# A change to a kernel

A Trainium2 kernel in raw Bass. Each change is traced through the code before it is run; then its result is given, and at the end why.

## The inputs

From the reference program:

~~~python
kernel_name = 'mk_vit_tower_postln_d4_tok_img256_r4_822c09'
~~~

The reference program's inputs, by name, type and shape:

~~~text
x: float32 [16, 3, 96, 96]
L0_tok_W: float32 [64, 768]
L0_tok_b: float32 [64]
L0_attn_ln_w: float32 [64]
L0_attn_ln_b: float32 [64]
L0_attn_Wu: float32 [64, 128]
L0_attn_bu: float32 [128]
L0_attn_Wv: float32 [64, 128]
L0_attn_bv: float32 [128]
L0_attn_Wbase: float32 [64, 128]
L0_attn_bbase: float32 [128]
L0_attn_q_w: float32 [1, 128]
L0_attn_q_b: float32 [1, 128]
L0_attn_k_w: float32 [1, 128]
L0_attn_k_b: float32 [1, 128]
L0_attn_w_rel: float32 [2047]
L0_attn_Wo: float32 [128, 64]
L0_attn_bo: float32 [64]
L0_ffn_gate_w: float32 [64, 8]
L0_ffn_gate_b: float32 [8]
L0_ffn_w1: float32 [8, 64, 256]
L0_ffn_b1: float32 [8, 256]
L0_ffn_w2: float32 [8, 256, 64]
L0_ffn_b2: float32 [8, 64]
L1_attn_nu_log: float32 [64]
L1_attn_theta_log: float32 [64]
L1_attn_gamma_log: float32 [64]
L1_attn_B_re: float32 [64, 64]
L1_attn_B_im: float32 [64, 64]
L1_attn_C_re: float32 [64, 64]
L1_attn_C_im: float32 [64, 64]
L1_ffn_router_w: float32 [8, 64]
L1_ffn_w1: float32 [8, 64, 64]
L1_ffn_b1: float32 [8, 64]
L1_ffn_w2: float32 [8, 64, 64]
L1_ffn_b2: float32 [8, 64]
L2_attn_Wq: float32 [64, 64]
L2_attn_Wk: float32 [64, 64]
L2_attn_Wv: float32 [64, 64]
L2_attn_Wo: float32 [64, 64]
L2_ffn_gamma: float32 [64]
L2_ffn_beta: float32 [64]
L2_ffn_Wr: float32 [64, 8]
L2_ffn_br: float32 [8]
L2_ffn_W1: float32 [8, 64, 128]
L2_ffn_b1: float32 [8, 128]
L2_ffn_W2: float32 [8, 128, 64]
L2_ffn_b2: float32 [8, 64]
L3_attn_W: float32 [64, 64]
L3_ffn_W1: float32 [64, 256]
L3_ffn_b1: float32 [256]
L3_ffn_Wg: float32 [256, 8]
L3_ffn_bg: float32 [8]
L3_ffn_Wd: float32 [8, 256, 64]
L3_ffn_bd: float32 [8, 64]
~~~

## The kernel

This version passes the check below. Parts that the changes do not touch are left out, as marked.

~~~python
from contextlib import ExitStack
import numpy as np
import concourse.bass as bass
from concourse import mybir
ALU = mybir.AluOpType
ACT = mybir.ActivationFunctionType
AX = mybir.AxisListType.X
F32 = mybir.dt.float32
BF16 = mybir.dt.bfloat16
I32 = mybir.dt.int32
P = 128
IMAGES, SIDE, PATCH, CHANNELS = 16, 96, 16, 3
POS = (SIDE // PATCH) ** 2
TOK = IMAGES * POS
D = 64
HALF = TOK // 2
TT, NT = 96, HALF // 96
PER = IMAGES // 2
IN_K = CHANNELS * PATCH * PATCH // P
E = 8
CAP = -(-5 * TOK // (4 * E))
MPE = 1024
HEADS, DH, TOP = 4, 16, 8
SPAD = 40
QT = 5
FT = 5
NEG = -1.0e30
EPS = 1e-5
FMAX = 3.4028234e38
PI = float(np.pi)
WIDTHS = [
# ... lines 32 to 45 left out
OFF = {}
# ... lines 47 to 50 left out
WCOLS = _at
GROUPS = {"tok": ("tok_w", "gamma_log"), "a0": ("bu", "bo_row"), "f0": ("gate_w", "w1_0"), "f0b": ("w2_0", "w2_0"),
          "cen": ("lru_c1", "b2_2"), "r1": ("lru_b1", "w1_1"), "r2": ("wq2", "w1_2"), "r3": ("W3", "Wd")}
CONST_WIDTHS = [("ident", P), ("ident2", P), ("centre", P), ("mean", 2), ("rope_c", POS), ("rope_s", POS), ("sign", 1),
                ("first", E)]
COFF = {}
# ... lines 57 to 60 left out
CCOLS = _at
BCONST_WIDTHS = [("ones_tri", 2 * TT), ("ident", P), ("id2", D), ("selk", QT * P)]
BOFF = {}
# ... lines 64 to 67 left out
BCOLS = _at
SEL1, SEL2 = 2 * E * P, E * P
SEMS = """tok_w const bconst sels maskk patch0 patch1 patch2 patch3 patch4 patch5
# ... lines 71 to 84 left out
def tower(nc, patches, weights, consts, bconsts, sels, maskk, bias3, scratch, out):
    with ExitStack() as ctx:
        def sb(name, shape, dt=F32):
            return ctx.enter_context(nc.sbuf_tensor(name, shape, dt))
        S = {n: ctx.enter_context(nc.semaphore(n)) for n in SEMS}
        X = sb("patch_sb", [P, IN_K, TOK])
        WT = sb("weights_sb", [P, WCOLS])
        CT = sb("consts_sb", [P, CCOLS])
        BT = sb("bconsts_sb", [P, BCOLS], BF16)
        SL = sb("selectors", [P, SEL1 + SEL2], BF16)
        def w(name, rows=P, r0=0):
            a, b = OFF[name]
            return WT[r0:r0 + rows, a:b]
        def c(name, rows=P, r0=0):
            a, b = COFF[name]
            return CT[r0:r0 + rows, a:b]
        def cb(name, rows=P, r0=0):
            a, b = BOFF[name]
            return BT[r0:r0 + rows, a:b]
        HP = sb("h", [P, HALF])
        XN = sb("xn", [P, HALF])
        XC = sb("centred", [P, HALF])
        SQ = sb("squares", [P, HALF])
        SD = sb("std", [P, 4 * NT])
        WRG, BRC = sb("router2_gamma", [P, 2 * E]), sb("router2_bias", [TT, E])
        RS = sb("rstd", [TT, 4 * NT])
# ... lines 111 to 114 left out
        V = sb("v_sb", [P, 8, P])
        QP, QS, KP, KS = (sb(n, [P, TOK]) for n in ("qp", "qs", "kp", "ks"))
        QF, KF = sb("q_rot", [P, TOK]), sb("k_rot", [P, TOK])
        ST, KT = sb("s_biased", [P, 8, POS]), sb("kernel_T", [P, 8, POS])
        UC = sb("u_ctx", [P, TOK])
# ... lines 120 to 123 left out
        ohb = sb("onehot_bf", [TT, 2 * NT, E], BF16)
        comb = sb("combine", [P, 2 * NT, E])
        comb3 = sb("combine_parts", [TT, 2 * NT, 3 * E], BF16)
        CT3 = sb("combine_parts_T", [P, HALF], BF16)
        CTF = sb("combine_parts_T32", [P, HALF])
        idle_in = sb("idle_operand", [P, 512], BF16)
        RING, GRING = 8, 4
        HR = sb("hidden", [P, RING, 2, HALF])
        HG = sb("hidden_gated", [P, GRING, 2, HALF])
        RY = sb("guard_y", [P, HALF])
# ... lines 134 to 143 left out
        WC, WS = sb("lru_wc", [P, TOK]), sb("lru_ws", [P, TOK])
        QA = sb("q_parts12", [P, QT * P], BF16)
        QB = sb("q_part3_sel", [P, QT * P], BF16)
        q2b = sb("q2_tmp", [D, QT * P], BF16)
        qres = sb("q_rest", [P, QT * P])
        KB = sb("k_parts_img", [P, POS * D], BF16)
        k1f = sb("k_rest", [TT, NT * P])
        kp3 = sb("k_parts_tok", [TT, 3, NT * P], BF16)
        SC = sb("scores", [P, QT, HEADS, SPAD])
        REP = sb("scores_rest", [P, QT, HEADS, SPAD])
        PR = sb("probs", [P, QT, HEADS, 64])
        top = sb("top8", [P, QT, HEADS, 8])
        X1 = X[:, :, :].rearrange("p k t -> p (k t)")
        SE = X1[:, 0:QT * HEADS * SPAD].rearrange("p (j h s) -> p j h s", j=QT, h=HEADS)
        TE = X1[:, QT * HEADS * SPAD:QT * HEADS * (SPAD + 8)].rearrange("p (j h s) -> p j h s", j=QT, h=HEADS)
        d20 = [sb(f"row_stat{i}", [P, QT * HEADS]) for i in range(2)]
        PT = sb("probs_T", [P, 2, QT * P])
        VB = sb("v_blockdiag", [P, 2, IMAGES, 2 * DH])
        CX = sb("ctx2_sb", [P, HALF])
        XT = sb("x3_T", [P, HALF])
        E3 = sb("exp3_sb", [P, 8, POS])
        S3 = sb("s3_sb", [P, 8, POS])
        r3 = [sb(f"row3_{i}", [P, 8]) for i in range(3)]
        ET = sb("probs3_T", [POS, 8, P])
        HB = sb("h_by_image", [POS, PER, P])
        HH = HR[:, 0:2, :, :].rearrange("p c h n -> p c (h n)")
        BR = sb("bias3_rows", [65, E * D])
        BT3, BR3 = sb("bias3_bf", [65, E * D], BF16), sb("bias3_rest", [65, E * D])
        BD3 = sb("bias3_parts", [65, E * D], BF16)
        one3 = sb("ones_bf", [65, P], BF16)
        YM = X[:, :, :].rearrange("p k t -> p (k t)")[:, 0:FT * (E + 1) * D].rearrange("p (i d e) -> p i d e", e=E + 1, d=D)
        LT = sb("logits3_T", [P, P + 64])
        R = sb("residual", [P, FT, D])
        R2, ss = sb("residual_sq", [P, FT, D]), sb("square_sums", [P, FT])
        O = sb("out_sb", [P, FT, D])
        warm = sb("table_warm", [1, 32])
        PS = ctx.enter_context(nc.psum_tensor("ps", [P, 8, 512], F32))
        ZA, ZB, G, YB, MB = 0, 2, 4, 6, 7
        def two(bank, rows=P, r0=0):
            return PS[r0:r0 + rows, bank:bank + 2, 0:HALF]
        def flat2(bank, n, rows=P):
            return PS[0:rows, bank:bank + 2, :].rearrange("p b f -> p (b f)")[:, 0:n]
        def halves(ap):
            return ap.rearrange("p (h n) -> p h n", h=2)
        psY = PS[:, YB, 0:HALF]
        psVar = PS[0:TT, G, 0:2 * NT]
        psBC = PS[:, G + 1, 0:HALF]
        psBC2 = PS[:, G, 0:HALF]
        psL = PS[0:TT, MB, 0:2 * NT * E].rearrange("p (i e) -> p i e", e=E)
        psN = PS[0:TT, MB, 64:64 + 2 * NT * E].rearrange("p (i e) -> p i e", e=E)
        psCT = PS[0:6 * E, MB, 128:128 + HALF // 2].bitcast(BF16)
        def cols(t):
            return slice(t * TT, (t + 1) * TT)
        def rows(h):
            return slice(h * 64, h * 64 + 64)
        def img(b):
            return (b % 2) * 64, b // 2
        FFN = {0: (2 * E, lambda ch: ch // 2), 1: (E // 2, lambda ch: ch), 2: (E, lambda ch: ch)}
        BASE = {0: 0, 1: 2 * E, 2: 2 * E + E // 2}
        GBASE = {0: 0, 1: E, 2: E + E // 2}
        CHUNKS = 2 * E + E // 2 + E
        GATE_AT = {0: [G] * (2 * E - 4) + [ZA] * 2 + [ZB] * 2, 1: [G, ZA, ZB, G], 2: [G, ZA, G, ZB, ZA, G, ZB, ZA]}
        block = ctx.enter_context(nc.Block())
        @block.sync
        def _(sp):
            def load(group, sem):
                a, b = OFF[GROUPS[group][0]][0], OFF[GROUPS[group][1]][1]
                sp.dma_start(WT[:, a:b], weights[:, a:b]).then_inc(S[sem], 16)
            load("tok", "tok_w")
            for k in range(IN_K):
                sp.dma_start(X[:, k, :], patches[k]).then_inc(S[f"patch{k}"], 16)
            sp.dma_start(CT[:, :], consts).then_inc(S["const"], 16)
            load("a0", "w_a0")
            load("cen", "w_cen")
            load("f0", "w_f0")
            sp.dma_start(BT[:, :], bconsts).then_inc(S["bconst"], 16)
            sp.wait_ge(S["rows_zero"], 3)
            sp.dma_start(SL[0:6 * E, :], sels).then_inc(S["sels"], 16)
            load("f0b", "w_f0b")
            load("r1", "w_r1")
            sp.dma_start(KB[112:120, :], maskk).then_inc(S["maskk"], 16)
            sp.wait_ge(S["zero3"], 3)
            sp.dma_start(BR[0:65:32, :], bias3).then_inc(S["bias3"], 16)
            for g in ("r2", "r3"):
                load(g, "w_" + g)
            for part in range(3):
                sp.wait_ge(S["k_parts"], part + 1)
                sp.dma_start(scratch[part].rearrange("(g p) e -> p g e", p=TT),
                             kp3[:, part, :].rearrange("p (g e) -> p g e", e=D)).then_inc(S["k_bounce"], 16)
            sp.wait_ge(S["k_bounce"], 3 * 16)
            sp.dma_start(KB[64:64 + 3 * IMAGES, :],
                         scratch.rearrange("a (b n) e -> (a b) (n e)", b=IMAGES)).then_inc(S["k_bcast"], 16)
            for q in range(FT):
                if q < FT - 1:
                    sp.wait_ge(S["out_act"], q + 1)
                else:
                    sp.wait_ge(S["out_dve"], 1)
                if q == 0:
                    for h in range(2):
                        sp.dma_start(out[h * HALF + 2 * P:(h + 1) * HALF, :], O[32 * h:32 * h + 32, 0, :])\
                            .then_inc(S["stored"], 16)
                else:
                    at = ((q - 1) // 2) * HALF + ((q - 1) % 2) * P
                    sp.dma_start(out[at:at + P, :], O[:, q, :]).then_inc(S["stored"], 16)
            sp.wait_ge(S["stored"], 6 * 16)
        @block.gpsimd
        def _(pool):
            steps = [0]
            def link(ins):
                steps[0] += 1
                ins.then_inc(S["pool_step"], 1)
                pool.wait_ge(S["pool_step"], steps[0])
            def gates32(n):
                pool.wait_ge(S["comb_t"], n + 1)
                pool.tensor_copy(CTF[0:6 * E, :], CT3[0:6 * E, :]).then_inc(S["ctf_ready"], 1)
# ... lines 259 to 300 left out
            pool.tensor_copy(KB[0:64, :].rearrange("p (s e) -> p s e", s=POS),
                             cb("id2", 64).unsqueeze(1).to_broadcast([64, POS, D])).then_inc(S["idrep"], 1)
            pool.wait_ge(S["idrep"], 1)
            pool.tensor_copy(QB[64:120, :], cb("selk", 56, 64)).then_inc(S["idrep"], 1)
# ... lines 305 to 310 left out
            for a, b in cut:
                pool.tensor_tensor(SE[:, a:b, :, :].rearrange("p j h s -> p (j h) s"),
                                   SC[:, a:b, :, :].rearrange("p j h s -> p (j h) s"),
                                   top[:, a:b, :, 0].rearrange("p j h -> p (j h)").unsqueeze(2)
                                   .to_broadcast([P, (b - a) * HEADS, SPAD]), ALU.subtract).then_inc(S["sub2"], 1)
            pool.wait_ge(S["top_sum"], 1)
            for n, (a, b) in enumerate(cut):
# ... lines 318 to 329 left out
            link(pool.tensor_copy(BT3[64:65, :], BR3[64:65, :]))
            pool.tensor_tensor(BD3[64:65, :], BR3[64:65, :], BT3[64:65, :], ALU.subtract).then_inc(S["bias3_split"], 1)
        @block.tensor
        def _(pe):
            mm = pe.matmul
            def idle(n, bank):
                for _ in range(n):
                    mm(PS[:, bank, :], idle_in[:, 0:P], idle_in[:, :], start=True, stop=True)
            def variance(k):
                idle(2, ZA)
                pe.wait_ge(S["sq"], k + 1)
                for t in range(NT):
                    last = mm(psVar[:, 2 * t:2 * t + 2], SQ[:, cols(t)], c("mean"), start=True, stop=True)
                last.then_inc(S["var"], 1)
            def broadcast(dst, at):
                for t in range(NT):
                    for h in range(2):
                        last = mm(dst[rows(h), cols(t)], RS[:, at + 2 * t + h:at + 2 * t + h + 1].to_broadcast([TT, D]),
                                  c("ident", TT)[:, 0:TT], start=True, stop=True)
                last.then_inc(S["bc"], 1)
            def spread(k):
                bank = MB if k == 4 else ZA
                idle(1 if k in (1, 3, 4) else 3, bank)
                pe.wait_ge(S["rs"], k + 1)
                broadcast(psBC, 0)
                idle(2, bank)
            def residual(name, stop=False):
                mm(psY, c(name), HP[:, :], start=True, stop=stop, skip_group_check=True)
            def logits(n, src, weight):
                for t in range(NT):
                    last = mm(PS[0:TT, MB, 2 * E * t:2 * E * (t + 1)], src[:, cols(t)], weight, start=True, stop=True)
                last.then_inc(S["logits"], 1)
            def ffn(n, src):
# ... lines 363 to 366 left out
                def up(ch):
                    z = ZA if ch % 2 == 0 else ZB
                    if ch >= 2:
                        pe.wait_ge(S["act_out"], BASE[n] + ch - 1)
                    for h in range(2):
                        last = mm(PS[:, z + h, 0:HALF], w1[rows(h), ch, :], src[rows(h), :], start=True, stop=True)
                    last.then_inc(S["z_done"], 1)
                def gate(g, bank, after=None):
                    if after is not None:
                        pe.wait_ge(S["gated"], BASE[n] + after + 1)
                    for h in range(2):
                        last = mm(PS[:, bank + h, 0:HALF], sel[:, g, h, :], CT3[:, :], start=True, stop=True)
                    last.then_inc(S["gates"], 1)
                def down(ch):
                    pe.wait_ge(S["gated"], BASE[n] + ch + 1)
                    for h in range(2):
                        last = mm(PS[rows(h), YB, 0:HALF], w2[:, ch, :], HG[:, ch % GRING, h, :],
                                  start=False, stop=(ch == chunks - 1), skip_group_check=True)
                    last.then_inc(S["y_done"], 1)
                def bias2(start):
                    pe.wait_ge(S["ctf_ready"], n + 1)
                    if n == 2:
                        pe.wait_ge(S["hp"], 6)
                    mm(psY, w(f"b2_{n}"), CTF[:, :], start=start, stop=False, skip_group_check=True)
# ... lines 391 to 546 left out
            pe.wait_ge(S["guarded"], 1)
            mm(psY, c("centre"), RY[:, :], start=False, stop=True, skip_group_check=True).then_inc(S["acc"], 1)
            variance(2)
            spread(2)
# ... lines 551 to 601 left out
            for j in range(QT):
                for g in range(j + 1):
# ... lines 604 to 609 left out
                    mm(PS[:, n % 4, 0:keys * D], QB[0:k2, j * P:(j + 1) * P],
                       KB[0:k2, g * 8 * D:(g * 8 + keys) * D], start=False, stop=True).then_inc(S["score_mm"], 1)
                    n += 1
            pe.wait_ge(S["score_red"], n)
# ... lines 614 to 630 left out
            for b8 in range(PER):
                for pair in range(2):
                    for h in range(2):
                        src = PT[:, pair, :].rearrange("p (j h n b) -> p h b j n", j=QT, h=2, b=8)
                        last = mm(PS[h * 64 + pair * 32:h * 64 + pair * 32 + 32, MB, b8 * SPAD:(b8 + 1) * SPAD]
                                  .rearrange("p (j n) -> p j n", j=QT),
                                  VB[:, pair, h * PER + b8, :], src[:, h, b8], start=True, stop=True)
            last.then_inc(S["ctx2_done"], 1)
            idle(2, ZA)
            pe.wait_ge(S["ctx2_ready"], 1)
            mm(psY, w("wo2"), CX[:, :], start=False, stop=True, skip_group_check=True).then_inc(S["acc"], 1)
            variance(5)
            pe.wait_ge(S["wr_gam"], 1)
            pe.wait_ge(S["xc"], 6)
            logits(2, XC, WRG[:, :])
            idle(1, ZA)
            pe.wait_ge(S["rs"], 6)
            broadcast(psBC2, 2 * NT)
            broadcast(psY, 0)
# ... lines 650 to 655 left out
            pe.wait_ge(S["hp"], 7)
            mm(PS[:, ZB, 0:HALF], w("W3"), HP[:, :], start=True, stop=True).then_inc(S["x3_done"], 1)
            for b8 in range(PER):
                last = pe.transpose(PS[0:POS, G + b8 // 4, (b8 % 4) * P:(b8 % 4 + 1) * P],
                                    HP[:, b8 * POS:(b8 + 1) * POS], c("ident"))
            last.then_inc(S["h3_t"], 1)
            residual("ident")
            pe.wait_ge(S["x3_ready"], 1)
            for b8 in range(PER):
                r0 = (b8 % 2) * 64
                for h in range(2):
                    last = mm(PS[r0:r0 + POS, ZA + h, (b8 // 2) * POS:(b8 // 2 + 1) * POS],
                              XT[rows(h), b8 * POS:(b8 + 1) * POS], HP[rows(h), b8 * POS:(b8 + 1) * POS],
                              start=True, stop=True)
            last.then_inc(S["s3_done"], 1)
# ... lines 671 to 674 left out
            for q in range(8):
                last = pe.transpose(z[:, q * P:(q + 1) * P], E3[:, q, :], c("ident"))
            last.then_inc(S["p3_t"], 1)
            idle(4, G)
            pe.wait_ge(S["p3_copied"], 1)
            for b8 in range(PER):
                r0 = (b8 % 2) * 64
                for h in range(2):
                    last = mm(PS[rows(h), YB, b8 * POS:(b8 + 1) * POS], HB[:, b8, rows(h)],
                              ET[:, 4 * h + b8 // 2, r0:r0 + POS], start=False, stop=True, skip_group_check=True)
            last.then_inc(S["acc"], 1)
            variance(7)
            spread(7)
            pe.wait_ge(S["hp"], 8)
            w13 = w("w1_3").rearrange("p (c f) -> p c f", c=2)
            for ch in range(2):
                for h in range(2):
                    last = mm(PS[:, (ZA if ch == 0 else ZB) + h, 0:HALF], w13[rows(h), ch, :], HP[rows(h), :],
                              start=True, stop=True)
                last.then_inc(S["z_done"], 1)
            def n3(q):
                return 64 if q == 0 else P
            def tok3(q, ch):
                return HH[:, ch, 4 * P:TOK] if q == 0 else HH[:, ch, (q - 1) * P:q * P]
            def y3(q):
                return PS[0:n3(q), 4 if q == 0 else q - 1, :]
            for h in range(2):
                mm(PS[32 * h:32 * h + 32, YB, 0:D], HP[:, 2 * P:HALF], c("ident")[:, rows(h)], start=True, stop=True)
            for q in range(1, FT):
                last = mm(PS[:, YB, q * D:(q + 1) * D], HP[:, ((q - 1) % 2) * P:((q - 1) % 2 + 1) * P],
                          c("ident")[:, rows((q - 1) // 2)], start=True, stop=True)
            last.then_inc(S["hres"], 1)
            pe.wait_ge(S["bias3_split"], 1)
            wd = w("Wd").rearrange("p (c f) -> p c f", c=2)
            def bias(q):
                mm(y3(q), one3[:, 0:n3(q)], BD3[:, :], start=True, stop=False, skip_group_check=True)
            def part(q, ch):
                return mm(y3(q), tok3(q, ch), wd[:, ch, :], start=False, stop=(ch == 1), skip_group_check=True)
            def logits_T(ch):
                for q in range(1, FT):
                    mm(PS[32 * (q - 1):32 * (q - 1) + E, MB, 0:P], w("Wg")[:, ch * E:(ch + 1) * E], tok3(q, ch),
                       start=False, stop=(ch == 1), skip_group_check=True)
                return mm(PS[0:E, MB, P:P + 64], w("Wg")[:, ch * E:(ch + 1) * E], tok3(0, ch),
                          start=False, stop=(ch == 1), skip_group_check=True)
            bias(0)
            mm(PS[:, MB, 0:P + 64], idle_in[:, 0:P], idle_in[:, 0:P + 64], start=True, stop=False, skip_group_check=True)
            pe.wait_ge(S["h3_ready"], 2)
            logits_T(0)
            pe.wait_ge(S["h3_ready"], 4)
            logits_T(1).then_inc(S["logits3_T"], 1)
            pe.wait_ge(S["wd_c"], 2)
            part(0, 0)
            pe.wait_ge(S["logits3_in"], 1)
            mm(PS[:, G + 1, E:FT * E].rearrange("p (g e) -> p g e", e=E), LT[:, 0:P],
               c("ident").rearrange("p (g r) -> p g r", r=32)[:, :, 0:E], start=True, stop=True)
            mm(PS[0:64, G + 1, 0:E], LT[:, P:P + 64], c("ident")[:, 0:E], start=True, stop=True)\
                .then_inc(S["logits"], 1)
            part(0, 1).then_inc(S["y3_done"], 1)
            for q in range(1, FT):
                bias(q)
                part(q, 0)
                part(q, 1).then_inc(S["y3_done"], 1)
        @block.scalar
        def _(act):
            steps = [0]
            def link(ins):
                steps[0] += 1
                ins.then_inc(S["act_step"], 1)
                act.wait_ge(S["act_step"], steps[0])
            def square(k, sem, count):
                act.wait_ge(S[sem], count)
                act.activation(SQ[:, :], psY, ACT.Square).then_inc(S["sq"], 1)
                act.wait_ge(S["var"], k + 1)
                if k == 5:
                    act.activation(SD[0:TT, 2 * NT:4 * NT], psVar, ACT.Sqrt, bias=eps[0:TT, 1:2], scale=1.0 + EPS)\
                       .then_inc(S["sd"], 1)
                act.activation(SD[0:TT, 0:2 * NT], psVar, ACT.Sqrt, bias=eps[0:TT, 0:1]).then_inc(S["sd"], 1)
            tables = [0]
            def table(func):
                tables[0] += 1
                act.activation(warm[:, tables[0]:tables[0] + 1], warm[:, 0:1], func)
            def hidden(n, func, chunk):
                for ch in chunk:
                    at = BASE[n] + ch
                    act.wait_ge(S["z_done"], at + 1)
                    if at >= RING:
                        act.wait_ge(S["gated"], at - RING + 1)
                    act.activation(HR[:, at % RING, :, :], two(ZA if ch % 2 == 0 else ZB), func,
                                   bias=w(f"b1_{n}")[:, ch:ch + 1]).then_inc(S["act_out"], 1)
            act.wait_ge(S["tok_w"], 16)
            link(act.activation(par[:, 0:1], w("nu"), ACT.Exp))
# ... lines 766 to 776 left out
            act.wait_ge(S["proj_base"], 1)
            act.activation(halves(B1[:, :]), two(ZA), ACT.Silu, bias=w("bbase")).then_inc(S["silu_base"], 1)
            act.wait_ge(S["proj_base_sw"], 1)
            act.activation(halves(B2[:, :]), two(G), ACT.Silu, bias=w("bbase_sw")).then_inc(S["silu_base"], 1)
            act.wait_ge(S["silu_base"], 2)
            for dst, src, nm_ in ((QP, B1, "q_%s"), (QS, B2, "q_%s_sw"), (KP, B1, "k_%s"), (KS, B2, "k_%s_sw")):
                act.activation(dst[:, :], src[:, :], ACT.Identity, bias=w(nm_ % "b"), scale=w(nm_ % "w"))\
                   .then_inc(S["rope_in"], 1)
            act.wait_ge(S["proj_v"], 1)
            act.activation(V[:, :, :].rearrange("p q e -> p (q e)"), flat2(ZB, 8 * P), ACT.Silu)\
               .then_inc(S["silu_v"], 1)
            act.wait_ge(S["proj_u"], 1)
            act.activation(halves(U[:, :]), two(YB), ACT.Silu, bias=w("bu")).then_inc(S["silu_u"], 1)
            table(ACT.Sqrt)
            square(1, "acc", 2)
            table(ACT.Exp)
            act.wait_ge(S["exp_in"], 1)
            act.activation(ex[0:TT, :, :], t8[0][0:TT, :, :], ACT.Exp).then_inc(S["exp_out"], 1)
            act.wait_ge(S["w_f0"], 16)
# ... lines 796 to 801 left out
            hidden(1, ACT.Gelu, range(1))
            act.wait_ge(S["exp_in"], 2)
            act.activation(m6[2][0:TT, :], m6[1][0:TT, :], ACT.Tanh, scale=0.5).then_inc(S["exp_out"], 1)
            hidden(1, ACT.Gelu, range(1, E // 2))
# ... lines 806 to 809 left out
            for hp in range(2):
                for h in range(2):
                    act.activation(VB[hp * 64:hp * 64 + POS, :, h * PER:(h + 1) * PER, hp * DH:(hp + 1) * DH],
                                   PS[hp * 64:hp * 64 + POS, G + h, 0:256].rearrange("p (b a d) -> p a b d", a=2, d=DH),
                                   ACT.Copy).then_inc(S["v2_ready"], 1)
            act.wait_ge(S["top_in"], 1)
            act.activation(TE[:, :, :, :], TE[:, :, :, :], ACT.Exp).then_inc(S["top_out"], 1)
# ... lines 817 to 820 left out
            act.wait_ge(S["prob2_t"], 2)
            act.activation(PT[:, 1, :], flat2(ZB, QT * P), ACT.Copy).then_inc(S["prob2_copied"], 1)
            act.wait_ge(S["ctx2_done"], 1)
            act.activation(CX[:, :].rearrange("p (b n) -> p b n", n=POS),
                           PS[:, MB, 0:PER * SPAD].rearrange("p (b n) -> p b n", n=SPAD)[:, :, 0:POS],
                           ACT.Copy).then_inc(S["ctx2_ready"], 1)
            square(5, "acc", 5)
            table(ACT.Gelu)
            act.wait_ge(S["w_r2"], 16)
            hidden(2, ACT.Gelu, range(2))
            act.wait_ge(S["exp_in"], 3)
            act.activation(m6[2][0:TT, :], m6[1][0:TT, :], ACT.Tanh, scale=0.5).then_inc(S["exp_out"], 1)
            hidden(2, ACT.Gelu, range(2, E))
# ... lines 834 to 836 left out
            act.wait_ge(S["x3_done"], 1)
            act.activation(XT[:, :], PS[:, ZB, 0:HALF], ACT.Copy).then_inc(S["x3_ready"], 1)
            act.wait_ge(S["h3_t"], 1)
            act.activation(HB[:, :, :].rearrange("p b d -> p (b d)"), flat2(G, PER * P, POS), ACT.Copy)\
               .then_inc(S["h3_copied"], 1)
            act.wait_ge(S["exp3_in"], 1)
            act.activation(E3[:, :, :], S3[:, :, :], ACT.Exp, scale=float(D) ** -0.5).then_inc(S["exp3_out"], 1)
            table(ACT.Sqrt)
            act.wait_ge(S["p3_t"], 1)
            act.activation(ET[:, :, :].rearrange("p q t -> p (q t)"), flat2(ZB, 8 * P, POS), ACT.Copy)\
               .then_inc(S["p3_copied"], 1)
            square(7, "acc", 6)
            table(ACT.Gelu)
            act.wait_ge(S["w_r3"], 16)
            for ch in range(2):
                act.wait_ge(S["z_done"], CHUNKS + ch + 1)
                for dst, a, b in ((HH[:, ch, 0:4 * P], 0, 2 * P), (HH[:, ch, 4 * P:TOK], 2 * P, HALF)):
                    act.activation(halves(dst), two(ZA if ch == 0 else ZB)[:, :, a:b], ACT.Gelu,
                                   bias=w("b1_3")[:, ch:ch + 1]).then_inc(S["h3_ready"], 1)
            act.wait_ge(S["logits3_T"], 1)
            act.activation(LT[:, :], PS[:, MB, 0:P + 64], ACT.Copy).then_inc(S["logits3_in"], 1)
            table(ACT.Exp)
            act.wait_ge(S["exp_in"], 4)
            act.activation(ex[:, 0:FT, :], t8[0][:, 0:FT, :], ACT.Exp).then_inc(S["exp_out"], 1)
            act.wait_ge(S["hres"], 1)
            act.activation(YM[0:64, 0, :, E], PS[0:64, YB, 0:D], ACT.Copy).then_inc(S["hres_in"], 1)
            act.activation(YM[:, 1:FT, :, E], PS[:, YB, D:FT * D].rearrange("p (q d) -> p q d", d=D), ACT.Copy)\
               .then_inc(S["hres_in"], 1)
            table(ACT.Sqrt)
            def squares3(q):
                p = 64 if q == 0 else P
                act.wait_ge(S["tile3"], q + 1)
                act.activation(R2[0:p, q, :], R[0:p, q, :], ACT.Square, accum_out=ss[0:p, q:q + 1]).then_inc(S["ss"], 1)
            def root3(a, b):
                act.wait_ge(S["ss"], b)
                act.activation(SD[:, a:b], ss[:, a:b], ACT.Sqrt, bias=eps[:, 0:1], scale=1.0 / D).then_inc(S["sd"], 1)
            def out3(q):
                p = 64 if q == 0 else P
                act.activation(O[0:p, q, :], R[0:p, q, :], ACT.Copy, scale=m6[5][0:p, q:q + 1]).then_inc(S["out_act"], 1)
            for q in range(3):
                squares3(q)
            root3(0, 3)
            act.wait_ge(S["rs"], 9)
            for q in range(3):
                out3(q)
            squares3(3)
            squares3(4)
            root3(3, FT)
            act.wait_ge(S["rs"], 10)
            out3(3)
        @block.vector
        def _(dve):
            steps = [0]
            def step(ins):
                steps[0] += 1
                ins.then_inc(S["dve_step"], 1)
            def sync():
                dve.wait_ge(S["dve_step"], steps[0])
            def link(ins):
                step(ins)
                sync()
            def centre_rows(a, parts, groups, sem):
                x = WT[0:parts, a:a + groups * D].rearrange("p (g d) -> p g d", d=D)
                link(dve.tensor_reduce(csum[0:parts, 0:groups], x, AX, ALU.add))
                sums = csum[0:parts, 0:groups].unsqueeze(2).to_broadcast([parts, groups, D])
                dve.scalar_tensor_tensor(x, sums, -1.0 / D, x, ALU.mult, ALU.add).then_inc(S[sem], 1)
            def variance(k):
                dve.wait_ge(S["sq"], k + 1)
                dve.tensor_copy(XC[:, :], psY).then_inc(S["xc"], 1)
                dve.wait_ge(S["sd"], k + 1 if k < 5 else k + 2)
                n = 4 * NT if k == 5 else 2 * NT
                dve.reciprocal(RS[:, 0:n], SD[0:TT, 0:n]).then_inc(S["rs"], 1)
            def normalise(k, dst, sem, spread=psBC):
                dve.wait_ge(S["bc"], k + 1 if k < 5 else k + 2)
                dve.tensor_tensor(dst, XC[:, :], spread, ALU.mult).then_inc(S[sem], 1)
            def col(x, p, n):
                return x[0:p, 0:n].unsqueeze(2).to_broadcast([p, n, E])
            def t_(x, p, n):
                return x[0:p, 0:n, :]
            def top_first(dst, score, best, tmp, mxi, p, n):
                link(dve.tensor_tensor(t_(tmp, p, n), t_(score, p, n), col(best, p, n), ALU.is_equal))
                link(dve.tensor_tensor(t_(tmp, p, n), t_(tmp, p, n),
                                       c("first", p).unsqueeze(1).to_broadcast([p, n, E]), ALU.mult))
                link(dve.tensor_reduce(mxi[0:p, 0:n], t_(tmp, p, n), AX, ALU.max))
                link(dve.tensor_tensor(t_(dst, p, n), t_(tmp, p, n), col(mxi, p, n), ALU.is_equal))
            def split_gates(n):
                link(dve.tensor_copy(comb3[:, :, 0:E], comb[0:TT, :, :]))
                link(dve.tensor_tensor(t8[1][0:TT, :, :], comb[0:TT, :, :], comb3[:, :, 0:E], ALU.subtract))
                link(dve.tensor_copy(comb3[:, :, E:2 * E], t8[1][0:TT, :, :]))
                dve.tensor_tensor(comb3[:, :, 2 * E:3 * E], t8[1][0:TT, :, :], comb3[:, :, E:2 * E],
                                  ALU.subtract).then_inc(S["comb_split"], 1)
                dve.wait_ge(S["comb_turned"], n + 1)
                dve.tensor_copy(CT3[0:6 * E, :], psCT).then_inc(S["comb_t"], 1)
                if n == 2:
                    normalise(5, HP[:, :], "hp", psY)
            def top2(n):
                p, k = TT, 2 * NT
                link(dve.tensor_reduce(m6[0][0:p, :], lg[0:p, :, :], AX, ALU.max))
                top_first(t8[2], lg, m6[0], t8[1], m6[3], p, k)
                link(dve.scalar_tensor_tensor(lg[0:p, :, :], t8[2][0:p, :, :], NEG, lg[0:p, :, :], ALU.mult, ALU.add))
                link(dve.tensor_reduce(m6[4][0:p, :], lg[0:p, :, :], AX, ALU.max))
                dve.tensor_tensor(m6[1][0:p, :], m6[4][0:p, :], m6[0][0:p, :], ALU.subtract).then_inc(S["exp_in"], 1)
                top_first(t8[3], lg, m6[4], t8[1], m6[3], p, k)
                dve.wait_ge(S["exp_out"], n + 1)
                step(dve.tensor_scalar(m6[3][0:p, :], m6[2][0:p, :], 0.5, 0.5, ALU.mult, ALU.add))
                link(dve.tensor_scalar(m6[5][0:p, :], m6[2][0:p, :], -0.5, 0.5, ALU.mult, ALU.add))
                step(dve.tensor_tensor(t8[3][0:p, :, :], t8[3][0:p, :, :], col(m6[3], p, k), ALU.mult))
                link(dve.tensor_tensor(t8[2][0:p, :, :], t8[2][0:p, :, :], col(m6[5], p, k), ALU.mult))
                link(dve.tensor_tensor(comb[0:p, :, :], t8[2][0:p, :, :], t8[3][0:p, :, :], ALU.add))
                split_gates(n)
            def gate_hidden(n):
                chunks, gate_of = FFN[n]
                for ch in range(chunks):
                    at = BASE[n] + ch
                    dve.wait_ge(S["act_out"], at + 1)
                    if at >= GRING:
                        dve.wait_ge(S["y_done"], at - GRING + 1)
                    dve.wait_ge(S["gates"], GBASE[n] + gate_of(ch) + 1)
                    dve.tensor_tensor(HG[:, at % GRING, :, :], HR[:, at % RING, :, :], two(GATE_AT[n][ch]), ALU.mult)\
                       .then_inc(S["gated"], 1)
# ... lines 957 to 959 left out
            dve.memset(CTF[:, :], 0.0).then_inc(S["rows_zero"], 1)
            dve.memset(BD3[:, :], 0.0).then_inc(S["zero3"], 1)
            dve.memset(one3[:, :], 1.0).then_inc(S["zero3"], 1)
            dve.memset(BR[:, :], 0.0).then_inc(S["zero3"], 1)
            dve.wait_ge(S["tok_w"], 16)
# ... lines 965 to 980 left out
            def imgs(x):
                return x[:, :].rearrange("p (b n) -> p b n", b=IMAGES)
            def parity(x):
                return x[:, :].rearrange("p (q a n) -> p a q n", a=2, n=POS)
# ... lines 985 to 1012 left out
            def router(n, scaled):
                p, k = TT, 2 * NT
                dve.wait_ge(S["logits"], n + 1)
                if scaled is not None:
                    dve.wait_ge(S["rs"], scaled + 1)
                    link(dve.tensor_tensor(lg[0:p, :, :], psL, col(RS, p, k), ALU.mult))
                if n == 0:
# ... lines 1020 to 1026 left out
            def in_order(x):
                return x.rearrange("p (h t) e -> p h t e", h=2)
            def by_tile(x):
                return x.rearrange("p (t h) e -> p h t e", h=2)
# ... lines 1031 to 1033 left out
            dve.tensor_tensor(t8[0][0:TT, :, :], lg[0:TT, :, :], col(m6[0], TT, 2 * NT), ALU.subtract)\
               .then_inc(S["exp_in"], 1)
            normalise(1, HP[:, :], "hp")
            top_first(t8[2], lg, m6[0], t8[1], m6[1], TT, 2 * NT)
# ... lines 1038 to 1059 left out
            def by_image(ap):
                return ap[:, :].rearrange("p (h b n) -> p h b n", h=2, b=8)
            def over_images(tab):
                return tab[:, :].unsqueeze(1).unsqueeze(1).to_broadcast([P, 2, 8, POS])
# ... lines 1064 to 1077 left out
            dve.wait_ge(S["k_done"], 1)
            dve.wait_ge(S["rs"], 5)
            psK = PS[0:TT, ZA, 0:NT * P].rearrange("p (t h e) -> p h t e", t=NT, h=2)
            def by_half(x):
                return x.rearrange("p (h t e) -> p h t e", h=2, t=NT)
# ... lines 1083 to 1091 left out
            def slots(x, r0=0, n=P):
                return x[r0:r0 + n, :].rearrange("p (j h r) -> p h j r", j=QT, h=2)
# ... lines 1094 to 1103 left out
            dve.wait_ge(S["wr_bet_mm"], 1)
            dve.tensor_tensor(BRC[:, :], PS[0:TT, MB, 0:E], w("br", TT), ALU.add).then_inc(S["wr_bet"], 1)
            dve.wait_ge(S["bias3"], 16)
            b3 = BR[:, :].rearrange("p (d e) -> p d e", e=E)
# ... lines 1108 to 1112 left out
            for j in range(QT):
                for g in range(j + 1):
                    keys = min(8, POS - 8 * g)
                    dve.wait_ge(S["score_mm"], n + 1)
                    dve.tensor_reduce(SC[:, j, :, 8 * g:8 * g + keys].rearrange("p h s -> p s h"),
                                      PS[:, n % 4, 0:keys * D].rearrange("p (s h d) -> p s h d", h=HEADS, d=DH),
                                      AX, ALU.max).then_inc(S["score_red"], 1)
                    n += 1
            dve.wait_ge(S["score_red"], n)
# ... lines 1122 to 1126 left out
            top20 = top[:, :, :, :].rearrange("p j h s -> p (j h) s")
            dve.tensor_tensor(te20, top20, top20[:, :, 0:1].to_broadcast([P, QT * HEADS, 8]), ALU.subtract)\
               .then_inc(S["top_in"], 1)
            for j in range(QT):
                if j == 2:
                    dve.wait_ge(S["top_out"], 1)
                    link(dve.tensor_reduce(d20[0][:, :], te20, AX, ALU.add))
                    dve.reciprocal(d20[1][:, :], d20[0][:, :]).then_inc(S["top_sum"], 1)
                for h in range(HEADS):
# ... lines 1136 to 1152 left out
            variance(6)
            normalise(6, HP[:, :], "hp")
            dve.wait_ge(S["w_r3"], 16)
            dve.wait_ge(S["bias3_c"], 1)
            wd = w("Wd").rearrange("p (c d e) -> p c d e", c=2, e=E)
            wd_sums = csum[:, E:3 * E].rearrange("p (c e) -> p c e", c=2)
            step(dve.tensor_reduce(wd_sums, w("Wd").rearrange("p (c d e) -> p c e d", c=2, e=E), AX, ALU.add))
            dve.wait_ge(S["s3_done"], 1)
            s3 = PS[:, ZA:ZA + 2, 0:4 * POS].rearrange("p h (q m) -> p h q m", q=4)
            def row3(x):
                return x[:, :].rearrange("p (h q) -> p h q", h=2).unsqueeze(3).to_broadcast([P, 2, 4, POS])
            def by3(x):
                return x[:, :, :].rearrange("p (h q) m -> p h q m", h=2)
            link(dve.tensor_reduce(r3[0][:, :].rearrange("p (h q) -> p h q", h=2), s3, AX, ALU.max))
            dve.tensor_tensor(by3(S3), s3, row3(r3[0]), ALU.subtract).then_inc(S["exp3_in"], 1)
            dve.wait_ge(S["exp3_out"], 1)
            link(dve.tensor_reduce(r3[1][:, :], E3[:, :, :], AX, ALU.add))
            link(dve.reciprocal(r3[2][:, :], r3[1][:, :]))
            dve.tensor_tensor(by3(E3), by3(E3), row3(r3[2]), ALU.mult).then_inc(S["p3_ready"], 1)
            sync()
            for ch in range(2):
                dve.scalar_tensor_tensor(wd[:, ch], wd_sums[:, ch].unsqueeze(1).to_broadcast([P, D, E]), -1.0 / D,
                                         wd[:, ch], ALU.mult, ALU.add).then_inc(S["wd_c"], 1)
            variance(7)
            normalise(7, HP[:, :], "hp")
            dve.wait_ge(S["logits"], 4)
            psL3 = PS[:, G + 1, 0:FT * E].rearrange("p (i e) -> p i e", e=E)
            link(dve.tensor_tensor(lg[:, 0:FT, :], psL3, w("bg").unsqueeze(1).to_broadcast([P, FT, E]), ALU.add))
            link(dve.tensor_reduce(m6[0][:, 0:FT], lg[:, 0:FT, :], AX, ALU.max))
            dve.tensor_tensor(t8[0][:, 0:FT, :], lg[:, 0:FT, :], col(m6[0], P, FT), ALU.subtract).then_inc(S["exp_in"], 1)
            top_first(t8[2], lg, m6[0], t8[1], m6[1], P, FT)
            dve.wait_ge(S["exp_out"], 4)
            link(dve.tensor_reduce(m6[2][:, 0:FT], ex[:, 0:FT, :], AX, ALU.add))
            link(dve.reciprocal(m6[3][:, 0:FT], m6[2][:, 0:FT]))
            dve.tensor_tensor(comb[:, 0:FT, :], t8[2][:, 0:FT, :], col(m6[3], P, FT), ALU.mult).then_inc(S["comb3_done"], 1)
            dve.wait_ge(S["comb3_done"], 1)
            def rows3(q):
                return 64 if q == 0 else P
            def gated3(q):
                p = rows3(q)
                dve.wait_ge(S["y3_done"], q + 1)
                step(dve.tensor_tensor(YM[0:p, q, :, 0:E],
                                       PS[0:p, 4 if q == 0 else q - 1, :].rearrange("p (d e) -> p d e", e=E),
                                       comb[0:p, q, :].unsqueeze(1).to_broadcast([p, D, E]), ALU.mult))
            def summed3(q):
                p = rows3(q)
                dve.wait_ge(S["hres_in"], 1 if q == 0 else 2)
                sync()
                dve.tensor_reduce(R[0:p, q, :], YM[0:p, q, :, :], AX, ALU.add).then_inc(S["tile3"], 1)
            def rstd3(n, a, b):
                dve.wait_ge(S["sd"], 10 + n)
                dve.reciprocal(m6[5][:, a:b], SD[:, a:b]).then_inc(S["rs"], 1)
            for q in range(FT):
                gated3(q)
                if q == FT - 1:
                    rstd3(0, 0, 3)
                summed3(q)
            rstd3(1, 3, FT)
            dve.wait_ge(S["rs"], 10)
            dve.tensor_scalar(O[:, FT - 1, :], R[:, FT - 1, :], m6[5][:, FT - 1:FT], None, ALU.mult)\
               .then_inc(S["out_dve"], 1)
def _constants():
    cst = np.zeros((P, CCOLS), np.float32)
    bcs = np.zeros((P, BCOLS), np.float32)
    def put(dst, off, name, a, r0=0):
        s, e = off[name]
        dst[r0:r0 + a.shape[0], s:e] = a.reshape(a.shape[0], -1)
    eye, eye64 = np.eye(P, dtype=np.float32), np.eye(D, dtype=np.float32)
    put(cst, COFF, "ident", eye)
    put(cst, COFF, "ident2", 2 * eye)
    put(cst, COFF, "centre", eye - np.kron(np.eye(2), np.full((D, D), 1.0 / D)))
    put(cst, COFF, "mean", np.kron(np.eye(2), np.full((D, 1), 1.0 / D)))
    half = P // 2
    freq = 10000.0 ** (-np.arange(half) / half)
    ang = (freq[:, None] * np.arange(POS)[None, :])
    put(cst, COFF, "rope_c", np.concatenate([np.cos(ang), np.cos(ang)]))
    put(cst, COFF, "rope_s", np.concatenate([-np.sin(ang), np.sin(ang)]))
    put(cst, COFF, "sign", np.concatenate([np.ones((64, 1)), -np.ones((64, 1))]))
    put(cst, COFF, "first", np.tile(E - np.arange(E), (P, 1)))
    put(bcs, BOFF, "ones_tri", np.stack([np.ones((TT, TT)), np.triu(np.ones((TT, TT)))], 1))
    put(bcs, BOFF, "ident", eye)
    put(bcs, BOFF, "id2", np.concatenate([eye64, eye64]))
    slot = np.arange(QT * P)
    image, own = (slot % P) // 64 * PER + slot % 8, slot % 64 // 8
    real = slot // P * 8 + own < POS
    put(bcs, BOFF, "selk", np.tile((np.arange(IMAGES)[:, None] == image) & real, (3, 1)).astype(np.float32), 64)
    put(bcs, BOFF, "selk", (np.arange(8)[:, None] == own).astype(np.float32), 64 + 3 * IMAGES)
    mask = np.where(np.arange(POS)[None, :, None] % 8 > np.arange(8)[:, None, None], NEG, 0.0)
    mask = np.broadcast_to(mask, (8, POS, D)).reshape(8, POS * D)
    sel1 = np.zeros((2, 3, E, E, 2, P))
    sel2 = np.zeros((2, 3, E, E // 2, 2, P))
    for h in range(2):
        for e in range(E):
            sel1[h, :, e, e, h, :] = 1
            sel2[h, :, e, e // 2, h, (e % 2) * D:(e % 2 + 1) * D] = 1
    sels = np.concatenate([sel1.reshape(6 * E, -1), sel2.reshape(6 * E, -1)], 1)
    bf = mybir.dt.np(BF16)
    return cst, bcs.astype(bf), sels.astype(bf), np.ascontiguousarray(mask).astype(bf)
def _pack(i):
    pk = np.zeros((P, WCOLS), np.float32)
    def put(name, a, r0=0):
        s, e = OFF[name]
        pk[r0:r0 + a.shape[0], s:e] = a.reshape(a.shape[0], -1)
    def col(name, a):
        put(name, a.reshape(-1, 1))
    def both(name, a):
        put(name, a)
        put(name, a, 64)
    def diag(name, a):
        r, n = a.shape
        s, e = OFF[name]
        pk[0:r, s:s + n] = a
        pk[r:2 * r, s + n:e] = a
    def over(name, a):
        put(name, np.tile(a.reshape(1, -1), (P, 1)))
    def swap(a):
        return np.concatenate([a[..., 64:], a[..., :64]], -1)
    put("tok_w", i["L0_tok_W"].T.reshape(IN_K, P, D).transpose(1, 0, 2))
    put("tok_b_row", np.tile(i["L0_tok_b"], 2).reshape(1, -1))
# ... lines 1272 to 1290 left out
    put("bo_row", np.tile(i["L0_attn_bo"], 2).reshape(1, -1))
    def parts(name, b2):
        diag(name, np.tile(b2, (3, 1)))
# ... lines 1294 to 1329 left out
def kernel(**inputs):
# ... lines 1331 to 1336 left out
    arrays = {
# ... lines 1338 to 1343 left out
        "bias3": np.tile(i["L3_ffn_bd"].T.reshape(1, -1), (3, 1)).astype(np.float32),
    }
    nc = bacc.Bacc("TRN2", target_bir_lowering=False, num_devices=1)
    args = [nc.dram_tensor(n, a.shape, mybir.dt.from_np(a.dtype), kind="ExternalInput").ap()
            for n, a in arrays.items()]
    scratch = nc.dram_tensor("k_scratch", (3, TOK, D), BF16, kind="Internal").ap()
    out = nc.dram_tensor("out_0", (TOK, D), F32, kind="ExternalOutput").ap()
# ... lines 1351 to 1354 left out
~~~

## The check

Each version is built for the chip and then run in the instruction-level simulator with its race detector on. The run must end, and the outputs must be finite and agree with the reference within bounds. A version can fail by a data race, a semaphore race, a deadlock, NaN or inf, wrong values, a read of memory that it has not written, or a refusal by the build. The simulator fills memory that was never written with NaN and refuses most reads of bytes that still belong to an earlier tile. The race detector takes semaphore waits and drains, with what follows from them, as order. Queue order serves between TensorE's matmuls and transposes, except in the row-tile case below; on another engine it does not order a compute instruction's write after an earlier compute instruction's read, whatever the distance. It also counts as data races, when nothing orders them, two engines on one PSUM bank and 32-partition quadrant, reads included; two matmuls from different row tiles of one tiling mode into one bank and quadrant; and two Pool instructions in which different Q7 cores both read or both write the same 16 partitions, the cores being counted from each operand's start partition. A wait on an engine's compute instruction covers its earlier compute instructions. Most reads of SBUF or PSUM bytes last written under another tensor's name are refused, padding included.

## Change 1, to the kernel above

~~~diff
--- before.py
+++ after.py
@@ -172,6 +172,11 @@
         BD3 = sb("bias3_parts", [65, E * D], BF16)
         one3 = sb("ones_bf", [65, P], BF16)
         YM = X[:, :, :].rearrange("p k t -> p (k t)")[:, 0:FT * (E + 1) * D].rearrange("p (i d e) -> p i d e", e=E + 1, d=D)
+        def pieces3(q):
+            return ((0, D // 2), (D // 2, D)) if q >= FT - 2 else ((0, D),)
+        def y3(q, a, b):
+            bank = (4, 0, 1, 2, 3)[q] if a == 0 else {FT - 2: G + 1, FT - 1: MB}[q]
+            return PS[0:64 if q == 0 else P, bank, 0:(b - a) * E]
         LT = sb("logits3_T", [P, P + 64])
         R = sb("residual", [P, FT, D])
         R2, ss = sb("residual_sq", [P, FT, D]), sb("square_sums", [P, FT])
@@ -696,20 +701,19 @@
                 return 64 if q == 0 else P
             def tok3(q, ch):
                 return HH[:, ch, 4 * P:TOK] if q == 0 else HH[:, ch, (q - 1) * P:q * P]
-            def y3(q):
-                return PS[0:n3(q), 4 if q == 0 else q - 1, :]
             for h in range(2):
                 mm(PS[32 * h:32 * h + 32, YB, 0:D], HP[:, 2 * P:HALF], c("ident")[:, rows(h)], start=True, stop=True)
-            for q in range(1, FT):
-                last = mm(PS[:, YB, q * D:(q + 1) * D], HP[:, ((q - 1) % 2) * P:((q - 1) % 2 + 1) * P],
-                          c("ident")[:, rows((q - 1) // 2)], start=True, stop=True)
+            for b in range(2):
+                last = mm(PS[:, YB, D + b * P:D + (b + 1) * P], HP[:, b * P:(b + 1) * P], c("ident"),
+                          start=True, stop=True)
             last.then_inc(S["hres"], 1)
             pe.wait_ge(S["bias3_split"], 1)
             wd = w("Wd").rearrange("p (c f) -> p c f", c=2)
-            def bias(q):
-                mm(y3(q), one3[:, 0:n3(q)], BD3[:, :], start=True, stop=False, skip_group_check=True)
-            def part(q, ch):
-                return mm(y3(q), tok3(q, ch), wd[:, ch, :], start=False, stop=(ch == 1), skip_group_check=True)
+            def bias(q, a=0, b=D):
+                mm(y3(q, a, b), one3[:, 0:n3(q)], BD3[:, a * E:b * E], start=True, stop=False, skip_group_check=True)
+            def part(q, ch, a=0, b=D):
+                return mm(y3(q, a, b), tok3(q, ch), wd[:, ch, a * E:b * E], start=False, stop=(ch == 1),
+                          skip_group_check=True)
             def logits_T(ch):
                 for q in range(1, FT):
                     mm(PS[32 * (q - 1):32 * (q - 1) + E, MB, 0:P], w("Wg")[:, ch * E:(ch + 1) * E], tok3(q, ch),
@@ -731,9 +735,12 @@
                 .then_inc(S["logits"], 1)
             part(0, 1).then_inc(S["y3_done"], 1)
             for q in range(1, FT):
-                bias(q)
-                part(q, 0)
-                part(q, 1).then_inc(S["y3_done"], 1)
+                for a, b in pieces3(q):
+                    if q == FT - 2 and a > 0:
+                        pe.wait_ge(S["exp_in"], 4)
+                    bias(q, a, b)
+                    part(q, 0, a, b)
+                    part(q, 1, a, b).then_inc(S["y3_done"], 1)
         @block.scalar
         def _(act):
             steps = [0]
@@ -860,7 +867,8 @@
             act.activation(ex[:, 0:FT, :], t8[0][:, 0:FT, :], ACT.Exp).then_inc(S["exp_out"], 1)
             act.wait_ge(S["hres"], 1)
             act.activation(YM[0:64, 0, :, E], PS[0:64, YB, 0:D], ACT.Copy).then_inc(S["hres_in"], 1)
-            act.activation(YM[:, 1:FT, :, E], PS[:, YB, D:FT * D].rearrange("p (q d) -> p q d", d=D), ACT.Copy)\
+            act.activation(YM[:, 1:FT, :, E].rearrange("p (h b) d -> p h b d", b=2),
+                           PS[:, YB, D:D + 2 * P].rearrange("p (b h d) -> p h b d", b=2, h=2), ACT.Copy)\
                .then_inc(S["hres_in"], 1)
             table(ACT.Sqrt)
             def squares3(q):
@@ -876,14 +884,15 @@
             for q in range(3):
                 squares3(q)
             root3(0, 3)
+            squares3(3)
+            root3(3, 4)
             act.wait_ge(S["rs"], 9)
             for q in range(3):
                 out3(q)
-            squares3(3)
-            squares3(4)
-            root3(3, FT)
             act.wait_ge(S["rs"], 10)
             out3(3)
+            squares3(4)
+            root3(4, FT)
         @block.vector
         def _(dve):
             steps = [0]
@@ -1188,27 +1197,36 @@
             dve.wait_ge(S["comb3_done"], 1)
             def rows3(q):
                 return 64 if q == 0 else P
-            def gated3(q):
+            def gated3(q, a, b):
                 p = rows3(q)
-                dve.wait_ge(S["y3_done"], q + 1)
-                step(dve.tensor_tensor(YM[0:p, q, :, 0:E],
-                                       PS[0:p, 4 if q == 0 else q - 1, :].rearrange("p (d e) -> p d e", e=E),
-                                       comb[0:p, q, :].unsqueeze(1).to_broadcast([p, D, E]), ALU.mult))
-            def summed3(q):
+                step(dve.tensor_tensor(YM[0:p, q, a:b, 0:E],
+                                       y3(q, a, b).rearrange("p (d e) -> p d e", e=E),
+                                       comb[0:p, q, :].unsqueeze(1).to_broadcast([p, b - a, E]), ALU.mult))
+            def summed3(q, a, b):
                 p = rows3(q)
                 dve.wait_ge(S["hres_in"], 1 if q == 0 else 2)
                 sync()
-                dve.tensor_reduce(R[0:p, q, :], YM[0:p, q, :, :], AX, ALU.add).then_inc(S["tile3"], 1)
+                ins = dve.tensor_reduce(R[0:p, q, a:b], YM[0:p, q, a:b, :], AX, ALU.add)
+                if b == D:
+                    ins.then_inc(S["tile3"], 1)
+                else:
+                    step(ins)
             def rstd3(n, a, b):
                 dve.wait_ge(S["sd"], 10 + n)
                 dve.reciprocal(m6[5][:, a:b], SD[:, a:b]).then_inc(S["rs"], 1)
+            done = 0
             for q in range(FT):
-                gated3(q)
                 if q == FT - 1:
                     rstd3(0, 0, 3)
-                summed3(q)
-            rstd3(1, 3, FT)
-            dve.wait_ge(S["rs"], 10)
+                for a, b in pieces3(q):
+                    done += 1
+                    dve.wait_ge(S["y3_done"], done)
+                    gated3(q, a, b)
+                    if q == FT - 1 and b == D:
+                        rstd3(1, 3, 4)
+                    summed3(q, a, b)
+            rstd3(2, 4, FT)
+            dve.wait_ge(S["rs"], 11)
             dve.tensor_scalar(O[:, FT - 1, :], R[:, FT - 1, :], m6[5][:, FT - 1:FT], None, ALU.mult)\
                .then_inc(S["out_dve"], 1)
 def _constants():
~~~

### Trace

1. Hunks in order.
 - Top level: new `pieces3` and a shared `y3(q, a, b)`; banks 4, 0, 1, 2, 3 for a=0, bank 5 (`G + 1`) for q=3 second half, bank 7 (`MB`) for q=4 second half.
 - PE: local `y3` removed; `hres` becomes two 128-column transposing matmuls into bank 6 columns 64..319; `bias` and `part` take d ranges.
 - PE loop: one pass per piece, `exp_in` wait before q=3's second piece, more `y3_done` increments.
 - ACT: residual copy re-indexed; `squares3`/`root3` order changed, three `root3` calls in place of two.
 - DVE: `gated3`/`summed3` per piece; `rstd3` three times; final wait `rs` 11.

2. Names. `y3` refers to `G`, `MB` and `PS`, assigned later in `tower`. It is only called inside the engine blocks, after those assignments, so the closure resolves. FT=5, so `{FT - 2: G + 1, FT - 1: MB}` is {3: 5, 4: 7}, consulted only when a=32, and only q=3 and 4 have such a piece. `n3` and `tok3` stay defined.

3. Does the `hres` rewrite keep the layout? Old: q=1+2h+b took tokens `HP[:, b*P:(b+1)*P]` with identity columns `rows(h)`, into columns q*64. New: column 64 + 128b + 64h + d holds HP row 64h+d at token 128b+p. The copy reads `"p (b h d) -> p h b d"` and writes `YM[:, 1:FT, :, E]` split as `(h b)`, so index 2h+b is q-1. This matches the store address `((q - 1) // 2) * HALF + ((q - 1) % 2) * P`. Both shapes are [128, 2, 2, 64], three free dims. Column 319 lies inside the 512 of bank 6.

4. Do the new start=True writes harm the q=0 residual in columns 0..63 of bank 6? The Trainium skill's PSUM page says `first_mm` clears bits and not data, over the bank and written quadrants. Nothing accumulates onto those columns afterwards, so the values stay.

5. Split matmuls. Piece (32, 64) uses `BD3[:, 256:512]` and `wd[:, ch, 256:512]`; f is ordered (d e), so these are d=32..63. Output is `PS[0:P, bank, 0:256]`, 256 fp32 columns in one bank. `bias` starts and two `part` calls accumulate. Each piece has its own bank, so no start clears another open group.

6. Bank 5: can the q=3 second piece overwrite router logits still being read, or collide with DVE? DVE's read is `link(dve.tensor_tensor(lg[:, 0:FT, :], psL3, ...))`, completed before the `t8[0]` subtract that raises `exp_in`. Count: router 0 gives 1, two `top2` calls give 2 and 3, the last router 4. `pe.wait_ge(S["exp_in"], 4)` therefore follows the read. The earlier `psBC` reader, `normalise(7)`, raises `hp` to 8, which PE has waited for.

7. Does that wait close a cycle? DVE needs `logits` 4 to reach it, and PE raises that before `part(0, 1)`. `normalise(7)` precedes it too and needs only `bc`. ACT is not on this path. No cycle.

8. Bank 7: the last reader is ACT's `LT` copy. PE executes `pe.wait_ge(S["logits3_in"], 1)`, raised by that copy, before the logits matmuls and so before q=4's second piece. Closed. Banks 0 to 3 were read by the Gelu, and `h3_ready` 4 was waited earlier.

9. Concurrency of PE and DVE over banks: while DVE reads bank 2, PE may write 5, 3 or 7; for 5, it may write 3 or 7; for 3, 7. No bank is revisited. ACT reads only bank 6 in that period, which PE has left.

10. `y3_done` by hand: q=0 gives 1, q=1 2, q=2 3, q=3 4 and 5, q=4 6 and 7. DVE's `done` runs 1 to 7 in the same order. A piece is read only after its own last matmul.

11. DVE reduction. q=3 piece a: `step` on the multiply, `sync()`, reduce into R[:, 3, 0:32], itself a step. Piece b: multiply into d 32..63, disjoint from what piece a read, then `sync()` and reduce with `tile3`. Is the first half of R visible to ACT at `tile3` 4? The second `sync()` waited for the first reduce, so yes. Residual column E is covered by `hres_in` 2, and for q=0 by 1. `tile3` ends at 5.

12. `sd`: norms k=0..7 give nine increments, k=5 giving two. Then `root3(0,3)` is 10, `root3(3,4)` 11, `root3(4,5)` 12; `rstd3` waits 10+n = 10, 11, 12. `rs`: eight from the norms, then 9, 10, 11. ACT waits 9 before out3(0..2) and 10 before out3(3); DVE waits 11.

13. Cross-engine order. ACT: squares 0..2, root (sd 10), square 3 (needs `tile3` 4), root (sd 11), rs 9, outs, rs 10, out3(3), square 4 (`tile3` 5), root (sd 12). DVE: `tile3` 4, rs 9 (needs sd 10), piece 4a, multiply 4b, rs 10 (needs sd 11), reduce giving `tile3` 5, rs 11 (needs sd 12). `tile3` 4 comes before every DVE wait on sd, and rs 10 before ACT's `tile3` 5 need. No cycle.

14. Shared small buffers. `m6[5]` columns 0:3, 3:4 and 4:5 are written apart; ACT's `scale` reads touch columns whose increment was waited. `SD` and `ss` columns are likewise disjoint. `SD[:, 3:4]` was last read by `variance(7)`'s reciprocal on DVE, before `tile3` 4. The final `tensor_scalar` reads R[:, 4] and m6[5] column 4 after rs 11, a later DVE increment than both R reductions.

15. Legality: `gated3` has one PSUM input and one SBUF broadcast of shape [p, b-a, 8]. The matmul operands keep their dtypes and row counts. The memsets behind `ss` and `eps` are in lines left out; their use is unchanged.

16. Weighing: no fault was met. The riskiest new access is PE's write of q=3's second half into bank 5, where router logits sat; `pe.wait_ge(S["exp_in"], 4)` closes it. The forecast is that the version should pass.

Verdict before the run: it passes the check (chance of passing: 92 in 100).

### Result

The version passed the check. It also gave the right result on a Trainium2 chip.

## Why change 1 passed

A near version failed with a data race:

~~~text
PsumBankConflict: PSUM bank conflict (core 0): DVE READ(ps) and the earlier PE WRITE(ps) both use PSUM bank 2, partitions 0-31, and nothing orders them: the earlier instruction is PE instruction #693 and engine DVE is only synchronized with PE instructions through #691.
Prior Instruction I-1112 :  PE Matmult out=[dt.float32@ps_set+1280:[[4096, 128], [1, 256]]] in=[dt.float32@weights_sb_set+9260:[[9516, 128], [1, 256]], dt.float32@hidden_set+832:[[4608, 128], [1, 128]]] start_tensor_calc=False stop_tensor_calc=True tile_size=(128, 128) tile_position=(0, 0)  update:S[y3_done]++1
[cut]
~~~

From that version to this one:

~~~diff
--- before.py
+++ after.py
@@ -175,4 +175,7 @@
         def pieces3(q):
             return ((0, D // 2), (D // 2, D)) if q >= FT - 2 else ((0, D),)
+        def y3(q, a, b):
+            bank = (4, 0, 1, 2, 3)[q] if a == 0 else {FT - 2: G + 1, FT - 1: MB}[q]
+            return PS[0:64 if q == 0 else P, bank, 0:(b - a) * E]
         LT = sb("logits3_T", [P, P + 64])
         R = sb("residual", [P, FT, D])
@@ -699,6 +702,4 @@
             def tok3(q, ch):
                 return HH[:, ch, 4 * P:TOK] if q == 0 else HH[:, ch, (q - 1) * P:q * P]
-            def y3(q):
-                return PS[0:n3(q), 4 if q == 0 else q - 1, :]
             for h in range(2):
                 mm(PS[32 * h:32 * h + 32, YB, 0:D], HP[:, 2 * P:HALF], c("ident")[:, rows(h)], start=True, stop=True)
@@ -709,8 +710,9 @@
             pe.wait_ge(S["bias3_split"], 1)
             wd = w("Wd").rearrange("p (c f) -> p c f", c=2)
-            def bias(q):
-                mm(y3(q), one3[:, 0:n3(q)], BD3[:, :], start=True, stop=False, skip_group_check=True)
-            def part(q, ch, a=0, b=E * D):
-                return mm(y3(q)[:, a:b], tok3(q, ch), wd[:, ch, a:b], start=False, stop=(ch == 1), skip_group_check=True)
+            def bias(q, a=0, b=D):
+                mm(y3(q, a, b), one3[:, 0:n3(q)], BD3[:, a * E:b * E], start=True, stop=False, skip_group_check=True)
+            def part(q, ch, a=0, b=D):
+                return mm(y3(q, a, b), tok3(q, ch), wd[:, ch, a * E:b * E], start=False, stop=(ch == 1),
+                          skip_group_check=True)
             def logits_T(ch):
                 for q in range(1, FT):
@@ -734,8 +736,10 @@
             part(0, 1).then_inc(S["y3_done"], 1)
             for q in range(1, FT):
-                bias(q)
                 for a, b in pieces3(q):
-                    part(q, 0, a * E, b * E)
-                    part(q, 1, a * E, b * E).then_inc(S["y3_done"], 1)
+                    if q == FT - 2 and a > 0:
+                        pe.wait_ge(S["exp_in"], 4)
+                    bias(q, a, b)
+                    part(q, 0, a, b)
+                    part(q, 1, a, b).then_inc(S["y3_done"], 1)
         @block.scalar
         def _(act):
@@ -1197,5 +1201,5 @@
                 p = rows3(q)
                 step(dve.tensor_tensor(YM[0:p, q, a:b, 0:E],
-                                       PS[0:p, 4 if q == 0 else q - 1, a * E:b * E].rearrange("p (d e) -> p d e", e=E),
+                                       y3(q, a, b).rearrange("p (d e) -> p d e", e=E),
                                        comb[0:p, q, :].unsqueeze(1).to_broadcast([p, b - a, E]), ALU.mult))
             def summed3(q, a, b):
~~~

The easiest place to break is the split of q=3 and q=4. PE fills the second half of a tile while DVE multiplies the first half out of PSUM. `y3_done` counts per piece, so nothing orders that second write against the read. The PSUM page of the Trainium skill says that two engines on one bank and quadrant at once collide, even on different columns; the checker counts this as a race.

The line that keeps it right is `bank = (4, 0, 1, 2, 3)[q] if a == 0 else {FT - 2: G + 1, FT - 1: MB}[q]`. Halves of q=3 lie in banks 2 and 5, and halves of q=4 in banks 3 and 7.

The near version kept both halves in `q - 1`, and its message shows this. The PE write at `ps_set+1280` with 256 columns is 2*512+256, the second half of bank 2, raising `y3_done`. DVE is only synchronized through #691 while the write is #693; the DVE READ is likely `gated3` of q=3's first half.

The borrowed banks are free: `pe.wait_ge(S["exp_in"], 4)` follows DVE's read of the logits in bank 5, and `pe.wait_ge(S["logits3_in"], 1)` follows ACT's copy from bank 7.

The trace in hindsight. The forecast was right. Step 9 decided it, with steps 6 and 8: each half has its own bank, and bank 5 and bank 7 are released before PE writes them. Recounted: `y3_done` reaches 7, `sd` 12, `rs` 11, `tile3` 5, each agreeing with the waits. One sentence of step 7 is false: ACT is on that path, since `logits` 4 follows ACT's `LT` copy through `logits3_in` and `variance(7)` waits for ACT's `sd`. PE has passed `logits3_in` and `hp` 8 before the `exp_in` wait, so its conclusion of no cycle stands. The totals of `exp_in`, `hp` and norms in steps 6 and 12 partly rest on left-out call sites, though the printed waits (`exp_in` 4, `sd` k + 2, `rs` 9) agree with them. Step 15 leaves the memsets behind `ss` and `eps` unseen. The pass settles those counts and the absence of a cycle in step 13; the chip's right result is reported separately.

To carry over. When a PSUM tile is split so that one engine reads the first piece while TensorE fills the next, check that the pieces lie in different banks, since disjoint columns do not help, and that each borrowed bank's last reader is waited for.
